# A change to a kernel

A Trainium2 kernel in raw Bass for eight cores. Each change is traced through the code before it is run; then its result is given, and at the end why.

## The inputs

From the reference program:

~~~python
kernel_name = 'mk_sandwich_d1_jaxref_1024_a1d1f6'
def setup_inputs(seed: int = 0):
    np.random.seed(seed)
    _w = jnp.asarray
    def _L0_attn_setup():
        import math
        import jax, jax.numpy as jnp
        import numpy as np
        B, T, E, H, L = (2, 2048, 1024, 16, 1024)
        key = jax.random.key(seed)
        ks = jax.random.split(key, 11)
        w = lambda k, shape: jax.random.normal(k, shape, jnp.float32) * 0.02
        return {'x': jax.random.normal(ks[0], (B, T, E), jnp.float32), 'Wq': w(ks[1], (E, E)), 'bq': jnp.zeros((E,), jnp.float32), 'Wk': w(ks[2], (E, E)), 'bk': jnp.zeros((E,), jnp.float32), 'Wv': w(ks[3], (E, E)), 'bv': jnp.zeros((E,), jnp.float32), 'Wl': w(ks[4], (E, L)), 'bl': jnp.zeros((L,), jnp.float32), 'Wo': w(ks[5], (L, E)), 'bo': jnp.zeros((E,), jnp.float32)}
    _L0_attn_in = _L0_attn_setup()
    def _L0_ffn_setup():
        import jax, jax.numpy as jnp
        import numpy as np
        B, S, D = (8, 4096, 1024)
        E, R, K = (6, 16, 2)
        key = jax.random.key(seed)
        ks = jax.random.split(key, 9)
        sc = 0.02
        return {'x': jax.random.normal(ks[0], (B, S, D), jnp.float32), 'base_W': jax.random.normal(ks[1], (D, D), jnp.float32) * sc, 'base_b': jax.random.normal(ks[2], (D,), jnp.float32) * sc, 'shared_A': jax.random.normal(ks[3], (R, D), jnp.float32) * sc, 'shared_B': jax.random.normal(ks[4], (D, R), jnp.float32) * sc, 'routed_A': jax.random.normal(ks[5], (E, R, D), jnp.float32) * sc, 'routed_B': jax.random.normal(ks[6], (E, D, R), jnp.float32) * sc, 'router_W': jax.random.normal(ks[7], (E, D), jnp.float32) * sc, 'router_b': jax.random.normal(ks[8], (E,), jnp.float32) * sc}
    _L0_ffn_in = _L0_ffn_setup()
    _d = {
        "L0_attn_x": _L0_attn_in["x"],
        "L0_attn_Wq": _L0_attn_in["Wq"],
        "L0_attn_bq": _L0_attn_in["bq"],
        "L0_attn_Wk": _L0_attn_in["Wk"],
        "L0_attn_bk": _L0_attn_in["bk"],
        "L0_attn_Wv": _L0_attn_in["Wv"],
        "L0_attn_bv": _L0_attn_in["bv"],
        "L0_attn_Wl": _L0_attn_in["Wl"],
        "L0_attn_bl": _L0_attn_in["bl"],
        "L0_attn_Wo": _L0_attn_in["Wo"],
        "L0_attn_bo": _L0_attn_in["bo"],
        "L0_ffn_base_W": _L0_ffn_in["base_W"],
        "L0_ffn_base_b": _L0_ffn_in["base_b"],
        "L0_ffn_shared_A": _L0_ffn_in["shared_A"],
        "L0_ffn_shared_B": _L0_ffn_in["shared_B"],
        "L0_ffn_routed_A": _L0_ffn_in["routed_A"],
        "L0_ffn_routed_B": _L0_ffn_in["routed_B"],
        "L0_ffn_router_W": _L0_ffn_in["router_W"],
        "L0_ffn_router_b": _L0_ffn_in["router_b"],
    }
    _x0 = _d["L0_attn_x"]
    _d["L0_attn_x"] = jax.random.normal(jax.random.fold_in(jax.random.key(seed), 1), (16, 2048, 1024), dtype=_x0.dtype)
    del _x0
    return _d
~~~

## The kernel

This version passes the check below. Parts that the changes do not touch are left out, as marked.

~~~python
import numpy as np
import ml_dtypes
from contextlib import ExitStack
import concourse.bass as bass
import concourse.mybir as mybir
from concourse.bass_utils import run_bass_kernel_spmd
F32 = mybir.dt.float32
BF16 = mybir.dt.bfloat16
U32 = mybir.dt.uint32
AF = mybir.ActivationFunctionType
ALU = mybir.AluOpType
NSEQ = 2
T = 2048
D = 1024
NCH = 8
SLT = 512
# ... lines 17 to 20 left out
NT = NSEQ * 16
NSTEP = NSEQ * 8 * 8 * 8
NM = NSTEP // 2
NU = 120
PARTS = {"q": 8, "k": 8, "v0": 8, "v1": 8, "fv": 8, "bo": 8, "z": 8, "y": 9, "h": 1,
# ... lines 26 to 35 left out
def score_end(seq, tq, j):
    return 8 * ((j * 8 + tq) if seq == 0 else (64 + tq * 8 + j)) + 8
class Plan:
# ... lines 39 to 46 left out
        self.due, self.mark = {}, {}
# ... lines 48 to 51 left out
        self.kqn, self.kqslot, self.kqcount = 0, {}, [0] * 4
        self.von, self.voslot, self.vocount = 0, {}, [0] * 4
# ... lines 54 to 58 left out
        self.filler = []
# ... lines 60 to 76 left out
    def later(self, dm, st):
        if self.tail:
            self.emit(st)
        else:
            self.due.setdefault(self.m + dm, []).append(st)
    def tick(self):
        for st in self.due.pop(self.m, []):
            self.emit(st)
    def past(self, name, dm):
        return lambda: self.tail or name in self.mark and self.m >= self.mark[name] + dm
# ... lines 87 to 95 left out
    def emit(self, st):
        kind = st[0]
        if kind in PARTS:
# ... lines 99 to 107 left out
        elif kind == "ln":
            n = len(self.ln_no)
            self.ln_no[st[1:]] = n
            xs = n % (4 if self.front else 2)
            self.xn_slot[st[1:]] = xs
            self.xn_wait[st[1:]] = self.xn_free[xs]
# ... lines 114 to 116 left out
        elif kind == "ln3":
            self.mark["x", st[1]] = self.m
            self.rstd("x", st[1])
        elif kind == "ga":
            self.mark["ga", st[1]] = self.m
            self.gates += 4
        elif kind == "gb":
            self.mark["gb", st[1]] = self.m
# ... lines 125 to 130 stand in the diff
            u = st[1]
            self.u_done.setdefault(u % 8, []).append(self.m)
        self.steps.append(st)
    def group_end(self, key):
        kind = key[0]
        if kind in ("ti", "fv", "v0") or kind == "k" and key[1] == 0:
# ... lines 137 to 144 stand in the diff
                self.k_direct.setdefault(mo, []).append(key)
            else:
                self.kq_slot(key)
# ... lines 148 to 181 left out
    def kq_slot(self, key):
        s = self.kqn % 4
        self.kqn += 1
        self.kqcount[s] += 1
        self.kqslot[key] = (s, self.kqcount[s])
    def parts(self, *key):
        cost = {"h": 8 * NA / 512.0}.get(key[0], 1.0)
        return [(cost, key + (i,), None) for i in range(PARTS[key[0]])]
    def run(self, pieces):
        for _, st, _ in pieces:
            self.emit(st)
    def add(self, st, cost=0.0, ready=None):
        self.filler.append((cost, st, ready))
    @staticmethod
    def held(group, ready):
        return [(group[0][0], group[0][1], ready)] + group[1:]
    @staticmethod
    def within(group, item, at=4):
# ... lines 200 to 239 left out
        for sl in range(3):
# ... lines 241 to 245 left out
        for sl in range(4):
# ... lines 247 to 249 left out
    def head_pair(self, j):
        out = []
        for sl in range(4):
# ... lines 253 to 260 left out
            else:
                out += self.parts("q", 0, sl, j)
            out += self.parts("v0", sl, j)
        return out
# ... lines 265 to 271 stand in the diff
            if sl == 3:
                qs.append([(0.0, ("late", "bw"), None)])
            qs += [self.parts("v1", sl, tt, jh) for tt in range(4) for jh in range(2)]
# ... lines 275 to 284 left out
        filler = self.filler
        self.need = {}
# ... lines 287 to 295 left out
        self.need[1] = len(filler)
        cost0 = lambda: sum(c for c, _, _ in filler)
        whole = cost0() + 6 * 96 + sum(c for b in ones for c, _, _ in b)
# ... lines 299 to 304 stand in the diff
                filler += ones.pop(0)
        self.n_in = len(filler)
        self.total0 = cost0()
    def u_ready(self, n):
        if n >= NT - 2:
            return ("ul", n) in self.mark and self.m >= self.mark["ul", n] + 1
        p = n // 2
        return p in self.u_done and len(self.u_done[p]) == (8 if n < 16 else 1) and self.m >= self.u_done[p][-1] + 1
    def build_second_half(self):
# ... lines 314 to 320 stand in the diff
            filler += parts("bo", h)
        add(("tu", 0, 0), 2.0, past(("l", 0), 2))
        def late(n):
            return n == NT - 4
        def t3_of(n):
            return [(2.0, ("t3", n, 0), past(("x", n), 3))]
# ... lines 327 to 338 left out
        for n in range(NT - 2):
# ... lines 340 to 348 left out
            elif late(n + 1):
                self.at_late = len(filler)
                add(("lu", n + 1), 0.0, u_ready(n + 1))
                add(("lu", n + 2), 0.0, u_ready(n + 2))
            z1 = parts("z", n, 1)
            filler += z1[:4] + (t3_of(n - 1) if n > 0 else []) + z1[4:6]
# ... lines 355 to 360 stand in the diff
                filler += y0[:2] + th_of(n - 2) + y0[2:6] + h + y0[6:] + y1[:4] + (tu if late(n + 1) else [])
            else:
                filler += h
                y1 = []
            filler += y1[4:6]
            add(("ln3", n), 0.0, past(("z", n), 3))
# ... lines 367 to 389 left out
    def build_stream(self):
        filler, n_in = self.filler, self.n_in
# ... lines 392 to 394 left out
        n_all = len(filler)
# ... lines 396 to 398 left out
        def rate_of(m):
# ... lines 400 to 402 left out
            if m < NM - 31:
                return min(max(left, 0.0) / (NM - 31.0 - m), 6.0)
            if m < NM - 15:
                return min(max(left + part2, 0.0) / (NM - 15.0 - m), 6.0)
            return 5.5
# ... lines 408 to 414 stand in the diff
                if n_all - len(filler) > n_in:
                    queued += cost
            self.steps.append(("qk", 2 * m))
# ... lines 418 to 420 left out
            while filler and credit > 0 and (filler[0][2] is None or filler[0][2]()):
                cost, st, _ = filler.pop(0)
# ... lines 423 to 434 left out
    def values(self, g):
        u, s, end, seq, tq, j, half = where(g)
# ... lines 437 to 439 left out
        if seq == 0:
            self.later(1, ("ust", u))
            if tq == 7:
                self.whole_pairs.add(j)
                self.steps.append(("kv", j, tuple(self.k_store.get(j, [])), tuple(self.v_store.get(j, []))))
        elif j == 7 and half is not None:
            self.mark["ul", NT - 2 + half] = self.m
# ... lines 447 to 454 stand in the diff
        filler, emit, parts = self.filler, self.emit, self.parts
        c, d = NT - 2, NT - 1
        def drain(keep, units=1e9):
            while len(filler) > keep and units > 0:
                cost, st, _ = filler.pop(0)
                emit(st)
# ... lines 461 to 484 left out
def build_nc():
    nc = bass.Bass("TRN2", target_bir_lowering=False, detect_race_conditions=False)
    dx = nc.dram_tensor("x", [NSEQ, T, D], F32, kind="ExternalInput").ap()
    dw = {n: nc.dram_tensor(n, [D, D], F32, kind="ExternalInput").ap()
          for n in ("wq", "wkT", "wvT", "wl", "wo", "bwT")}
    dastk = nc.dram_tensor("astk", [D, NA], F32, kind="ExternalInput").ap()
    dbstk = nc.dram_tensor("bstk", [112, D], F32, kind="ExternalInput").ap()
    dbcols = nc.dram_tensor("bcols", [128, 32], F32, kind="ExternalInput").ap()
    drows = nc.dram_tensor("rows", [2, D], F32, kind="ExternalInput").ap()
# ... lines 494 to 502 stand in the diff
        base = (nc.sbuf_base + 31) // 32 * 32
        ctx.enter_context(nc.sbuf_tensor("slab", [128, 212480], mybir.dt.uint8))
        def place(name, off, shape, dt):
            return nc.alloc_sbuf_tensor_at(name, [128] + shape, dt, offset=base + off)
        wq_sb = place("wq_sb", 0, [NCH, D], BF16)
        wkl_sb = place("wkl_sb", 16384, [NCH, D], BF16)
# ... lines 509 to 514 left out
        xfm = [place("xfm%d" % i, X0 + 8192 * i, [NCH, SLT], BF16) for i in range(4)]
        X1 = 147968
        wl_sb = place("wl_sb", X1, [NCH, D], BF16)
        q0_sb = [place("q0_sb%d" % i, 164352 + 4096 * i, [T], BF16) for i in range(2)]
        p_sb = [place("p_sb%d" % i, 172544 + 2048 * i, [1024], BF16) for i in range(4)]
        xst = [place("xst%d" % i, 180736 + 4096 * i, [D], F32) for i in range(3)]
        xn = [place("xn%d" % i, 193024 + 2048 * i, [D], BF16) for i in range(2)]
        xst += [place("xst%d" % (3 + i), 168448 + 4096 * i, [D], F32) for i in range(3)]
        xn += [place("xn%d" % (2 + i), 197120 + 2048 * i, [D], BF16) for i in range(2)]
# ... lines 524 to 529 stand in the diff
        astk = place("astk_sb", X0 + 24576, [NCH, NA], BF16)
        bstk = place("bstk_sb", X0 + 26464, [D], BF16)
        urow = [place("urow%d" % i, X0 + 28544 + 2048 * i, [D], BF16) for i in range(2)]
        wo_sb = place("wo_sb", 0, [NCH, D], BF16)
        bw_sb = place("bw_sb", 16384, [NCH, D], BF16)
        x2 = [place("x2_%d" % i, 32768 + 4096 * i, [D], F32) for i in range(4)]
# ... lines 536 to 551 left out
        bcols = sm("bcols_sb", [32], F32)
# ... lines 553 to 556 left out
        st = {k: [sm("st%s%d" % (k, i), [14], F32) for i in range(4)] for k in "axzy"}
# ... lines 558 to 576 left out
        def new(name):
            return ctx.enter_context(nc.semaphore(name))
        full = [new("full%d" % i) for i in range(8)]
        empt = [new("empty%d" % i) for i in range(8)]
        def filled(key):
            b, n = P.at[key]
            return full[b], n
        def emptied(key):
            b, n = P.at[key]
            return empt[b], n
        scores, exps, values, norms, recips = (new(n) for n in ("scores", "exps", "values", "norms", "recips"))
        xn0_ok, xn1_ok, xn3_ok, xn3_last = (new(n) for n in ("xn0_ok", "xn1_ok", "xn3_ok", "xn3_last"))
        stat = {k: new("stat_" + k) for k in "axzy"}
        aggr = {k: new("aggr_" + k) for k in "axzy"}
        rstd = new("rstd")
        zapp, zsum, yapp, ysum = (new(n) for n in ("zapp", "zsum", "yapp", "ysum"))
        zapp_l, zsum_l, yapp_l, ysum_l = (new(n) for n in ("zapp_l", "zsum_l", "yapp_l", "ysum_l"))
# ... lines 594 to 604 stand in the diff
        q_us = [new("q_us%d" % i) for i in range(2)]
        q_ur = [new("q_ur%d" % i) for i in range(2)]
        q_y = [new("q_y%d" % i) for i in range(2)]
        FRONT_END = ("fb", "v", 1)
        X0_LAST = ("v0", 3, 7)
        IN1_LAST = ("v1", 3, 3, 1)
        ROW2 = {0: 2, 1: 1}
        def xfm_of(seq, sl):
            return sl if seq == 0 else 4 + sl % 2
# ... lines 614 to 624 left out
        def _(t):
# ... lines 626 to 631 left out
            def one(key, i, n, cols, lhs, rhs):
                r = t.matmul(ps(key)[:, 0:cols], lhs, rhs, start=(i == 0), stop=(i == n - 1))
                if i == n - 1:
                    r.then_inc(full[P.at[key][0]], 1)
# ... lines 636 to 641 left out
            for step in P.steps:
                kind, key = step[0], step[:-1]
                if kind == "qk":
                    g = step[1]
                    u, s, _, seq, tq, j, half = where(g)
# ... lines 647 to 652 left out
                    if seq == 0 and tq == 0 and s % 2 == 0:
                        t.wait_ge(*emptied(("k", 0, s // 2, j)))
                    if seq == 0 and tq % 2 == 0 and s == 0:
                        t.wait_ge(*emptied(("q", 0, tq // 2, j)))
                    if seq == 1 and tq == 0 and s == 0:
                        if j in P.k_store:
# ... lines 659 to 666 stand in the diff
                        t.wait_ge(empt[2 * slot], P.front_fills[2 * slot])
                        t.wait_ge(empt[2 * slot + 1], P.front_fills[2 * slot + 1])
                    for ci in range(n):
# ... lines 670 to 675 left out
                    r.then_inc(scores, 1)
                elif kind == "pv":
                    g = step[1]
                    u, s, end, seq, tq, j, half = where(g)
# ... lines 680 to 682 left out
                    if seq == 0 and tq == 0 and s % 2 == 0:
                        t.wait_ge(*emptied(("v0", s // 2, j)))
                    if seq == 1 and tq == 0 and s == 0:
                        if j in P.v_store:
                            t.wait_ge(q_vl[j], 16 * len(v_quads(P.v_store[j])))
                        for kk in P.v_direct.get(j, [])[-2:]:
                            t.wait_ge(*emptied(kk))
# ... lines 690 to 727 left out
                elif kind == "fv":
# ... lines 729 to 734 left out
                    one(key, k, NCH, 512, wvT_sb[:, k, i * 128:(i + 1) * 128], wl_sb[:, k, h * 512:(h + 1) * 512])
                elif kind == "ti":
                    _, seq, tt, _ = step
                    t.wait_ge(*xn_done(seq, tt))
                    wait_bank(key)
                    transposes(key, xn[P.xn_slot[seq, tt]])
# ... lines 741 to 749 stand in the diff
                        wait_bank(key)
                    one(key, k, NCH, SLT, wkl_sb[:, k, mo * 128:(mo + 1) * 128], xfm[xfm_of(seq, sl)][:, k, :])
# ... lines 752 to 766 stand in the diff
                        if sl == 0 and j == 0:
                            for ii in range(NCH):
                                t.wait_ge(*emptied(("fv", ii, 1)))
# ... lines 770 to 800 left out
                elif kind == "z":
                    _, n, h, k = step
                    if k == 0:
                        if h == 0:
                            t.wait_ge(*emptied(("tu", n)))
# ... lines 806 to 815 left out
                elif kind == "h":
                    n = step[1]
                    t.wait_ge(*emptied(("t3", n)))
# ... lines 819 to 828 left out
                elif kind == "y":
                    _, n, h, k = step
                    if k == 0:
                        if h == 0:
                            t.wait_ge(*emptied(("t3", n)))
# ... lines 834 to 836 left out
                    if k == NCH and h == 0:
                        t.wait_ge(*emptied(("th", n)))
# ... lines 839 to 843 left out
        def _(v):
# ... lines 845 to 850 left out
            def leave(key, out, in_):
                v.wait_ge(*filled(key))
                v.tensor_copy(out, in_).then_inc(empt[P.at[key][0]], 1)
            def biased(key, out, col, scale):
                v.wait_ge(*filled(key))
                v.tensor_scalar(out, ps(key), col, scale, ALU.add, ALU.mult).then_inc(empt[P.at[key][0]], 1)
            def stats(kind, n, half, src):
                r = v.bn_stats(st[kind][n % 4][:, 6 * half:6 * half + 6], src)
                if half == 1:
                    r.then_inc(stat[kind], 1)
                    v.wait_ge(stat[kind], n + 1)
                    v.bn_aggr(st[kind][n % 4][:, 12:14], st[kind][n % 4][:, 0:12]).then_inc(aggr[kind], 1)
            v.wait_ge(q_const, 48)
            for step in P.steps:
                kind, key = step[0], step[:-1]
                last = kind in PARTS and step[-1] == PARTS[kind] - 1
                if kind == "pv":
                    g = step[1]
                    u, s, end, seq, tq, j, half = where(g)
# ... lines 870 to 878 left out
                    if seq == 0:
                        o = u0[u % 4][:]
                        if u >= 4:
                            v.wait_ge(q_u0[u % 4], 16 * (u // 4))
                    else:
# ... lines 884 to 887 left out
                        if u == 64:
                            v.wait_ge(*filled(X0_LAST))
# ... lines 890 to 899 left out
                elif kind == "fb":
                    _, n, h, _ = step
                    o = (0 if n == "k" else 8) + 4 * h
                    v.wait_ge(*filled(key))
                    v.tensor_tensor(bklc[:, o:o + 4], ps(key)[:, 0:4], bcols[:, 24 + 4 * h:28 + 4 * h],
                                    ALU.add).then_inc(empt[P.at[key][0]], 1)
# ... lines 906 to 908 left out
                elif kind == "ln":
                    _, seq, tt = step
                    slot, count, _ = P.xslot[seq, tt]
# ... lines 912 to 915 left out
                    v.wait_ge(q_x[slot], 16 * count)
                    stats("a", n, 0, xst[slot][:, 0:512])
                    stats("a", n, 1, xst[slot][:, 512:1024])
                elif kind == "ti" and P.ev[key] == "V":
# ... lines 920 to 925 stand in the diff
                    _, _, sl, mo, _ = step
                    if sl == 0 and mo == 0:
                        v.wait_ge(*emptied(("fb", "k", 1)))
                    biased(key, k_sb[:, mo, sl * SLT:(sl + 1) * SLT], bklc[:, mo:mo + 1], 1.0)
                elif kind == "k" and last and step[1] == 1:
                    _, _, sl, mo, _ = step
                    if key in P.kqslot:
                        s, count = P.kqslot[key]
                        if count > 1:
                            v.wait_ge(q_kq[s], 16 * (count - 1))
                        biased(key, kq[s][:], bklc[:, mo:mo + 1], 1.0)
                    else:
                        v.wait_ge(values, score_end(0, 7, mo))
                        biased(key, k_sb[:, mo, sl * SLT:(sl + 1) * SLT], bklc[:, mo:mo + 1], 1.0)
                elif kind == "q" and last and step[1] == 0:
                    _, _, sl, mo, _ = step
                    if mo == 1 and sl == 0:
                        v.wait_ge(xn0_ok, 16)
# ... lines 944 to 949 stand in the diff
                    if count > 1:
                        v.wait_ge(q_kq[s], 16 * (count - 1))
                    else:
                        v.wait_ge(*filled(P.xn_free[2 + s // 2]))
                    biased(key, kq[s][:], bcols[:, mo:mo + 1], 0.125)
# ... lines 955 to 961 left out
                elif kind == "v1" and last:
# ... lines 963 to 966 left out
                    v.wait_ge(*filled(key))
                    if nd:
                        v.wait_ge(values, score_end(0, 7, jh * 4 + nd - 1))
                        dst = v_sb[:, jh * 4:jh * 4 + nd, tok * 130:(tok + 1) * 130]
                        r = v.tensor_copy(dst.rearrange("p j (h c) -> p j h c", h=2)[:, :, :, 0:64], src[:, 0:nd])
                    if nd < 4:
                        s, count = P.voslot[key]
                        if count > 1:
                            v.wait_ge(q_vo[s], 16 * (count - 1))
# ... lines 976 to 980 left out
                elif kind == "fold_end":
                    for h in range(2):
                        v.wait_ge(*emptied(("fb", "v", h)))
# ... lines 984 to 989 left out
                elif kind == "bo" and last:
# ... lines 991 to 993 left out
                    v.wait_ge(*filled(key))
                    v.tensor_tensor(bo_t[:, h * 512:(h + 1) * 512], ps(key), bo_t[:, h * 512:(h + 1) * 512],
                                    ALU.add).then_inc(empt[P.at[key][0]], 1)
                elif kind == "tu":
                    n = step[1]
                    if n >= 2:
# ... lines 1000 to 1005 stand in the diff
                    if n == 0 and h == 0:
                        for i in range(2):
                            v.wait_ge(*emptied(("bo", i)))
# ... lines 1009 to 1011 left out
                    v.wait_ge(*filled(key))
                    v.tensor_tensor(o, ps(key), bo_t[:, h * 512:(h + 1) * 512],
                                    ALU.add).then_inc(empt[P.at[key][0]], 1)
                    v.wait_ge(*emptied(key))
                    stats("z", n, h, o)
                elif kind == "zadd":
                    i = step[1]
                    slot, count, _ = P.xslot["u", NT - 1]
                    o = x2[(NT - 1) % 4][:, i * 512:(i + 1) * 512]
                    if i == 0:
                        v.wait_ge(q_x[slot], 16 * count)
                    v.wait_ge(zapp_l, i + 1)
                    v.tensor_tensor(o, o, xst[slot][:, i * 512:(i + 1) * 512], ALU.add).then_inc(zsum_l, 1)
# ... lines 1025 to 1031 left out
                elif kind == "t3":
                    n = step[1]
                    if n >= 2:
                        v.wait_ge(*filled(("y", n - 2, 1)))
                    leave(key, x3fm[n % 2][:], psb(key).rearrange("p (c t) -> p c t", c=NCH))
                elif kind == "h":
                    s = step[1] % 2
                    v.wait_ge(*filled(key))
# ... lines 1040 to 1058 left out
                elif kind == "gb":
# ... lines 1060 to 1066 left out
                    if n >= 2:
                        v.wait_ge(*filled(("th", n - 2)))
# ... lines 1069 to 1078 left out
                elif kind == "th":
                    n = step[1]
                    if n >= 2:
                        v.wait_ge(*filled(("y", n - 2, 1)))
                    leave(key, hT[n % 2][0:112, :], psb(key)[0:112, 0:128])
                elif kind == "y" and last:
# ... lines 1085 to 1088 left out
                    v.wait_ge(*filled(key))
                    v.tensor_tensor(o, ps(key), bb_t[:, h * 512:(h + 1) * 512],
                                    ALU.add).then_inc(empt[P.at[key][0]], 1)
                    v.wait_ge(*emptied(key))
                    stats("y", n, h, o)
                elif kind == "yadd":
# ... lines 1095 to 1097 left out
                    v.tensor_tensor(o, o, x2[(NT - 1) % 4][:, i * 512:(i + 1) * 512], ALU.add).then_inc(ysum_l, 1)
        @block.scalar
        def _(a):
            def leave(key, out, in_):
                a.wait_ge(*filled(key))
# ... lines 1103 to 1109 left out
            for step in P.steps:
                kind, key = step[0], step[:-1]
                last = kind in PARTS and step[-1] == PARTS[kind] - 1
                if kind == "qk":
                    g = step[1]
                    a.wait_ge(scores, g + 1)
# ... lines 1116 to 1124 left out
                elif kind == "ln" and step[1] == 0:
                    _, seq, tt = step
                    n, slot = P.ln_no[seq, tt], P.xslot[seq, tt][0]
                    if P.xn_wait[seq, tt]:
                        a.wait_ge(*filled(P.xn_wait[seq, tt]))
# ... lines 1130 to 1136 left out
                elif kind == "k" and last and step[1] == 0 and P.ev[key] == "S":
                    _, _, sl, mo, _ = step
                    a.wait_ge(*emptied(("fb", "k", mo // 4)))
                    a.wait_ge(*filled(key))
# ... lines 1141 to 1149 left out
                elif kind == "ln3" and step[1] == NT - 1:
                    n = NT - 1
                    a.wait_ge(*filled(("t3", n - 2)))
# ... lines 1153 to 1163 left out
        def _(g):
            def rstd_of(kind, n):
                s_, r_, c = st[kind][n % 4], rs[kind][n % 4], 3 * P.rs_no[kind, n]
                g.wait_ge(aggr[kind], n + 1)
                g.tensor_scalar(r_[:, 0:1], s_[:, 13:14], EPS, None, ALU.add).then_inc(rstd, 1)
# ... lines 1169 to 1172 left out
            def apply(kind, n, out, src, done):
                r_ = rs[kind][n % 4]
                g.wait_ge(rstd, 3 * P.rs_no[kind, n])
                g.tensor_scalar(out, src, r_[:, 1:2], r_[:, 2:3], ALU.mult, ALU.add).then_inc(done, 1)
            for k in range(NCH):
                g.dma_start(out=wkT_sb[:, k, :], in_=dw["wkT"][k * 128:(k + 1) * 128, :]).then_inc(q_row[k], 16)
                g.dma_start(out=wl_sb[:, k, 0:512], in_=dw["wl"][k * 128:(k + 1) * 128, 0:512]).then_inc(q_row[k], 16)
            for k in range(NCH):
                g.dma_start(out=wl_sb[:, k, 512:D],
                            in_=dw["wl"][k * 128:(k + 1) * 128, 512:D]).then_inc(q_row[NCH + k], 16)
# ... lines 1183 to 1186 left out
            for h, sem in enumerate((q_wq0, q_wq1)):
# ... lines 1188 to 1193 left out
            for step in P.steps:
                kind, key = step[0], step[:-1]
                last = kind in PARTS and step[-1] == PARTS[kind] - 1
                if kind == "ln":
# ... lines 1198 to 1200 left out
                    if seq == 1:
                        g.wait_ge(*filled(P.xn_wait[seq, tt]))
                        apply("a", n, xn[P.xn_slot[seq, tt]][:], xst[slot][:], xn1_ok)
                elif kind == "fold_end":
                    g.wait_ge(*filled(FRONT_END))
# ... lines 1206 to 1212 stand in the diff
                elif kind == "late":
                    g.wait_ge(*filled(("k", 1, 3, 7)))
                    g.dma_start(out=bw_sb[:], in_=wsrc("bwT")).then_inc(q_bw, 16)
                elif kind == "z" and last and step[2] == 1:
                    n = step[1]
                    slot, count, _ = P.xslot["u", n]
                    rstd_of("z", n)
                    if n < NT - 1:
                        apply("z", n, x2[n % 4][:], x2[n % 4][:], zapp)
                        g.wait_ge(zapp, n + 1)
                        g.wait_ge(q_x[slot], 16 * count)
                        g.tensor_tensor(x2[n % 4][:], x2[n % 4][:], xst[slot][:], ALU.add).then_inc(zsum, 1)
                elif kind == "ln3":
                    n = step[1]
                    rstd_of("x", n)
                    if n < NT - 1:
                        if n >= 2:
                            g.wait_ge(*filled(("t3", n - 2)))
# ... lines 1231 to 1236 left out
                elif kind == "ysum":
# ... lines 1238 to 1241 left out
                    g.tensor_tensor(y_sb[n % 2][:], y_sb[n % 2][:], x2[n % 4][:], ALU.add).then_inc(ysum, 1)
        @block.sync
        def _(y):
            y.dma_start(out=identb[:], in_=didb).then_inc(q_const, 16)
            y.dma_start(out=bcols[:], in_=dbcols).then_inc(q_const, 16)
            y.dma_start(out=small[:], in_=dsm).then_inc(q_const, 16)
            y.wait_ge(q_wvTa, 16)
            def load_x(key, seq, tt):
                slot, _, old = P.xslot[key]
                if old is not None and old[0] == "xn":
                    y.wait_ge(*xn_done(*old[1]))
# ... lines 1253 to 1277 stand in the diff
                    y.wait_ge(*emptied(key))
                    y.dma_start(out=k_scr[mo, :, sl * SLT:(sl + 1) * SLT], in_=kq[s][:]).then_inc(q_kq[s], 16)
                elif kind == "v1" and last and key in P.voslot:
                    _, sl, tt, jh, _ = step
                    nd, s = P.direct[key], P.voslot[key][0]
                    y.wait_ge(*emptied(key))
                    y.dma_start(out=v_scr[jh * 4 + nd:jh * 4 + 4, :, sl * 4 + tt, :].rearrange("j p c -> p j c"),
# ... lines 1285 to 1290 stand in the diff
                    _, j, ks, vs = step
                    y.wait_ge(values, score_end(0, 7, j))
                    for kk in ks:
                        s, count = P.kqslot[kk]
                        y.wait_ge(q_kq[s], 16 * count)
                        sl = kk[2]
                        y.dma_start(out=k_sb[:, j, sl * SLT:(sl + 1) * SLT],
                                    in_=k_scr[j, :, sl * SLT:(sl + 1) * SLT]).then_inc(q_kl[j], 16)
                    for quad in v_quads(vs):
                        t0, n = quad[0][0], len(quad)
                        assert [tok for tok, _ in quad] == list(range(t0, t0 + n))
                        for _, kk in quad:
                            s, count = P.voslot[kk]
                            y.wait_ge(q_vo[s], 16 * count)
# ... lines 1305 to 1314 stand in the diff
                    y.wait_ge(norms, u + 1)
                    y.dma_start(out=u_scr[0, 2 * tq:2 * tq + 2, :, j * 128:(j + 1) * 128].rearrange("t p c -> p t c"),
                                in_=u0[u % 4][:]).then_inc(q_u0[u % 4], 16)
# ... lines 1318 to 1322 left out
                elif kind == "lu":
                    n = step[1]
                    p = n // 2
                    if n == 0:
                        y.wait_ge(*filled(IN1_LAST))
                    if n >= 2:
                        y.wait_ge(*filled(("tu", n - 2)))
                    if n < 16:
                        y.wait_ge(q_u0[p % 4], 16 * ((56 + p) // 4 + 1))
# ... lines 1332 to 1351 left out
def _prep(inp):
# ... lines 1353 to 1372 left out
    bcols = np.zeros((128, 32), np.float32)
# ... lines 1374 to 1393 left out
~~~

## The check

Each version is built for the chip and then run in the instruction-level simulator with its race detector on. The run must end, and the outputs must be finite and agree with the reference within bounds. A version can fail by a data race, a semaphore race, a deadlock, NaN or inf, wrong values, a read of memory that it has not written, or a refusal by the build. The simulator fills memory that was never written with NaN and refuses most reads of bytes that still belong to an earlier tile.

## Change 1, to the kernel above

~~~diff
--- before.py
+++ after.py
@@ -125,6 +125,8 @@
             self.gates += 4
         elif kind == "ffn0":
             self.gates += 4
+        elif kind == "wl":
+            self.mark[st] = self.m
         elif kind == "lu":
             self.mark["l", st[1]] = self.m
         elif kind == "ust":
@@ -137,8 +139,15 @@
             self.ev[key] = self.evict_engine()
         if kind == "ti":
             self.xn_free[self.xn_slot[key[1:]]] = key
+        elif kind == "q" and key[1:3] == (1, 0):
+            self.kq_slot(key)
         elif kind == "q" and key[1] == 1:
-            self.kq_slot(key)
+            _, _, sl, mo = key
+            if mo < NCH - 1:
+                self.later(1, ("wl", sl, mo + 1))
+            elif sl < 3:
+                self.later(1, ("xl", sl + 1))
+                self.later(1, ("wl", sl + 1, 0))
         elif kind == "k" and key[1] == 1:
             _, _, sl, mo = key
             if mo in self.whole_pairs:
@@ -265,7 +274,7 @@
     def build_first_half(self):
         ones = []
         for sl in range(4):
-            qs = [self.parts("q", 1, sl, mo) for mo in range(NCH)]
+            qs = [self.parts("q", 1, 0, mo) for mo in range(NCH)] if sl == 0 else [[(0.0, ("xs", sl), None)]]
             if sl == 3:
                 qs.append([(0.0, ("late", "wo"), None)])
             qs += [self.parts("k", 1, sl, mo) for mo in range(NCH)]
@@ -299,6 +308,8 @@
         for j in range(2, 8):
             filler += self.head_pair(j)
             self.need[j] = len(filler)
+            if j == 2:
+                self.add(("ws",))
             if j == 7:
                 self.add(("x0_end",))
             while ones and (j == 7 or cost0() < whole * j / 8.0):
@@ -314,7 +325,20 @@
         filler, add, parts, past, held = self.filler, self.add, self.parts, self.past, self.held
         def u_ready(n):
             return lambda: self.u_ready(n)
+        late_q = [(sl, mo) for sl in range(1, 4) for mo in range(NCH)]
+        self.q_need = {}
+        def q_of():
+            if not late_q:
+                return
+            sl, mo = late_q.pop(0)
+            slot_free = NM // 2 + 64 * (sl - 1) + 1
+            group = parts("q", 1, sl, mo)
+            filler.extend(held(group, lambda: self.m >= slot_free and self.past(("wl", sl, mo), 2)()))
+            if mo == NCH - 1:
+                self.q_need[NM // 2 + 64 * sl] = len(filler)
         add(("ffn0",))
+        add(("xl", 1))
+        add(("wl", 1, 0))
         add(("lu", 0), 0.0, u_ready(0))
         add(("lu", 1), 0.0, u_ready(1))
         for h in range(2):
@@ -355,6 +379,9 @@
             if n > 1:
                 gates(n - 2, 1)
             filler += z1[6:]
+            q_of()
+            if n % 4 == 2:
+                q_of()
             h = h_of(n - 1) if n > 0 else []
             if n > 1:
                 y0, y1 = y_of(n - 2, 0), y_of(n - 2, 1)
@@ -408,7 +435,8 @@
         for m in range(NM):
             self.m = m
             self.tick()
-            while m % 32 == 0 and n_all - len(filler) < (n_in if m == NM // 2 else self.need.get(m // 32, 0)):
+            while m % 32 == 0 and n_all - len(filler) < (n_in if m == NM // 2 else self.need.get(
+                    m // 32, self.q_need.get(m, 0))):
                 cost, st, _ = filler.pop(0)
                 self.emit(st)
                 credit -= cost
@@ -447,8 +475,6 @@
         elif j == 7:
             self.steps.append(("usb", 8 + tq))
             self.u_done[8 + tq] = [self.m]
-            if tq % 2 == 1 and tq // 2 + 2 < 4:
-                self.later(2, ("ldq", tq // 2 + 2))
     def build_last(self):
         self.tail = True
         self.ring, self.rn = list(range(8)), 0
@@ -494,9 +520,11 @@
     dsm = nc.dram_tensor("small", [128, 16], F32, kind="ExternalInput").ap()
     didb = nc.dram_tensor("identbf", [128, 128], BF16, kind="ExternalInput").ap()
     dout = nc.dram_tensor("out", [NSEQ, T, D], F32, kind="ExternalOutput").ap()
-    q_scr = nc.dram_tensor("q_scr", [4, 128, NCH, SLT], BF16, kind="Internal").ap()
+    q_scr = nc.dram_tensor("q_scr", [128, NCH, SLT], BF16, kind="Internal").ap()
     k_scr = nc.dram_tensor("k_scr", [NCH, 128, T], BF16, kind="Internal").ap()
     u_scr = nc.dram_tensor("u_scr", [NSEQ, 16, 128, D], BF16, kind="Internal").ap()
+    w_scr = nc.dram_tensor("w_scr", [NCH, 128, NCH, 128], BF16, kind="Internal").ap()
+    x_scr = nc.dram_tensor("x_scr", [4, 128, NCH, SLT], BF16, kind="Internal").ap()
     v_scr = nc.dram_tensor("v_scr", [NCH, 128, 16, 130], BF16, kind="Internal").ap()
     P = Plan()
     with ExitStack() as ctx:
@@ -524,6 +552,8 @@
         kq = [place("kq%d" % i, 197120 + 1024 * i, [SLT], BF16) for i in range(4)]
         vout = [place("vout%d" % i, 201216 + 1056 * i, [4, 130], BF16) for i in range(4)]
         u0 = [place("u0_%d" % i, 205440 + 512 * i, [2, 128], BF16) for i in range(4)]
+        xq = place("xq", 197120, [NCH, SLT], BF16)
+        wqb = place("wqb", 205312, [NCH, 128], BF16)
         xfm += [place("xfm%d" % (4 + i), X1 + 8192 * i, [NCH, SLT], BF16) for i in range(2)]
         u_sb = [place("u_sb%d" % i, X0 + 4096 * i, [2, D], BF16) for i in range(2)]
         q_sb = [place("q_sb%d" % i, X0 + 8192 + 8192 * i, [NCH, SLT], BF16) for i in range(2)]
@@ -594,11 +624,13 @@
         ones_ok, bvlb_ok, gate_v, gate_e, hm_ok = (new(n) for n in ("ones_ok", "bvlb_ok", "gate_v", "gate_e", "hm_ok"))
         q_const, q_bkv, q_wvTa, q_wvTb, q_wq0, q_wq1, q_wo, q_bw, q_lora, q_rows = (
             new("q_" + n) for n in ("const", "bkv", "wvTa", "wvTb", "wq0", "wq1", "wo", "bw", "lora", "rows"))
+        q_ws, q_xl, q_wl = (new("q_" + n) for n in ("ws", "xl", "wl"))
+        q_xs = [None] + [new("q_xs%d" % i) for i in range(1, 4)]
         q_row = [new("q_row%d" % i) for i in range(2 * NCH)]
         q_x = [new("q_x%d" % i) for i in range(6)]
         q_kq = [new("q_kq%d" % i) for i in range(4)]
         q_vo = [new("q_vo%d" % i) for i in range(4)]
-        q_ql = [new("q_ql%d" % i) for i in range(2)]
+        q_ql = new("q_ql")
         q_kl = [new("q_kl%d" % i) for i in range(NCH)]
         q_vl = [new("q_vl%d" % i) for i in range(NCH)]
         q_u0 = [new("q_u0_%d" % i) for i in range(4)]
@@ -659,8 +691,11 @@
                             t.wait_ge(q_kl[j], 16 * len(P.k_store[j]))
                         for kk in P.k_direct.get(j, []):
                             t.wait_ge(*emptied(kk))
-                    if seq == 1 and tq % 2 == 0 and j == 0 and s == 0:
-                        t.wait_ge(q_ql[(tq // 2) % 2], 16 * (tq // 4 + 1))
+                    if seq == 1 and tq == 0 and j == 0 and s == 0:
+                        t.wait_ge(q_ql, 16)
+                    if seq == 1 and tq in (2, 4, 6) and j == 0 and s == 0:
+                        for mo in range(NCH):
+                            t.wait_ge(*emptied(("q", 1, tq // 2, mo)))
                     if g >= 2:
                         t.wait_ge(exps, g - 1)
                     else:
@@ -741,9 +776,9 @@
                 elif kind == "k":
                     _, seq, sl, mo, k = step
                     if k == 0:
-                        if seq == 0 and mo == 0:
+                        if mo == 0 and (seq == 0 or sl > 0):
                             for tt in range(4):
-                                t.wait_ge(*emptied(("ti", 0, 4 * sl + tt)))
+                                t.wait_ge(*emptied(("ti", seq, 4 * sl + tt)))
                         if (seq, sl, mo) == (0, 0, 0):
                             for i in range(NCH):
                                 t.wait_ge(*emptied(("fk", 1, i)))
@@ -752,15 +787,22 @@
                 elif kind == "q":
                     _, seq, sl, mo, k = step
                     if k == 0:
-                        if seq == 1 and mo == 0:
+                        if seq == 1 and mo == 0 and sl == 0:
                             for tt in range(4):
-                                t.wait_ge(*emptied(("ti", 1, 4 * sl + tt)))
+                                t.wait_ge(*emptied(("ti", 1, tt)))
+                        if seq == 1 and sl > 0:
+                            if mo == 0:
+                                t.wait_ge(q_xl, 16 * sl)
+                            t.wait_ge(q_wl, 16 * (NCH * (sl - 1) + mo + 1))
                         if seq == 0 and sl == 0 and mo == 0:
                             t.wait_ge(q_wq0, 16)
                         if (seq, sl, mo) == (1, 0, 4):
                             t.wait_ge(q_wq1, 16)
                         wait_bank(key)
-                    one(key, k, NCH, SLT, wq_sb[:, k, mo * 128:(mo + 1) * 128], xfm[xfm_of(seq, sl)][:, k, :])
+                    if seq == 1 and sl > 0:
+                        one(key, k, NCH, SLT, wqb[:, k, :], xq[:, k, :])
+                    else:
+                        one(key, k, NCH, SLT, wq_sb[:, k, mo * 128:(mo + 1) * 128], xfm[xfm_of(seq, sl)][:, k, :])
                 elif kind == "v0":
                     _, sl, j, i = step
                     if i == 0:
@@ -920,6 +962,8 @@
                     _, seq, tt, _ = step
                     if seq == 1 and tt % 4 == 0:
                         v.wait_ge(*filled(FRONT_END if tt < 8 else ("v1", tt // 4 - 2, 3, 1)))
+                    if seq == 1 and tt == 12:
+                        v.wait_ge(q_xs[1], 16)
                     leave(key, xfm[xfm_of(seq, tt // 4)][:, :, (tt % 4) * 128:(tt % 4 + 1) * 128],
                           psb(key).rearrange("p (c t) -> p c t", c=NCH))
                 elif kind == "k" and last and step[1] == 0 and P.ev[key] == "V":
@@ -944,6 +988,13 @@
                     if mo > 1:
                         v.wait_ge(scores, score_end(0, 2 * sl + 1, mo - 2))
                     biased(key, q0_sb[mo % 2][:, sl * SLT:(sl + 1) * SLT], bcols[:, mo:mo + 1], 0.125)
+                elif kind == "q" and last and step[2] > 0:
+                    _, _, sl, mo, _ = step
+                    if mo == 0 and sl == 1:
+                        v.wait_ge(*filled(X0_LAST))
+                    elif mo == 0:
+                        v.wait_ge(scores, score_end(1, 2 * (sl - 2) + 1, 7))
+                    biased(key, q_sb[sl % 2][:, mo, :], bcols[:, mo:mo + 1], 0.125)
                 elif kind == "q" and last:
                     _, _, sl, mo, _ = step
                     s, count = P.kqslot[key]
@@ -1000,6 +1051,7 @@
                         v.wait_ge(*filled(("z", n - 2, 1)))
                     else:
                         v.wait_ge(*filled(IN1_LAST))
+                        v.wait_ge(q_xs[3], 16)
                     leave(key, ut[n % 2][:], psb(key).rearrange("p (c t) -> p c t", c=NCH))
                 elif kind == "z" and last:
                     _, n, h, _ = step
@@ -1206,7 +1258,10 @@
                     g.memset(v_sb[:, 4:8, :].rearrange("p j (t c) -> p j t c", c=65)[:, :, :, 64:65],
                              1.0).then_inc(ones_ok, 1)
                 elif kind == "late" and step[1] == "wo":
-                    g.wait_ge(*filled(("q", 1, 3, 7)))
+                    g.wait_ge(*filled(("q", 1, 0, 7)))
+                    g.wait_ge(*filled(("q", 0, 3, 7)))
+                    g.wait_ge(*filled(X0_LAST))
+                    g.wait_ge(q_ws, 16)
                     g.dma_start(out=wo_sb[:], in_=wsrc("wo")).then_inc(q_wo, 16)
                     g.dma_start(out=astk[:], in_=dastk.rearrange("(k p) o -> p k o", p=128)).then_inc(q_lora, 16)
                     g.dma_start(out=bstk[0:112, :], in_=dbstk).then_inc(q_lora, 16)
@@ -1253,25 +1308,16 @@
                 elif old is not None:
                     y.wait_ge(zsum, old[1] + 1)
                 y.dma_start(out=xst[slot][:], in_=dx[seq, tt * 128:(tt + 1) * 128, :]).then_inc(q_x[slot], 16)
-            def load_q(sl):
-                if sl < 2:
-                    y.wait_ge(*filled(X0_LAST))
-                else:
-                    y.wait_ge(scores, score_end(1, 2 * (sl - 2) + 1, 7))
-                for s in range(4):
-                    y.wait_ge(q_kq[s], 16 * max(P.kqslot["q", 1, sl, mo][1] for mo in range(NCH)
-                                                if P.kqslot["q", 1, sl, mo][0] == s))
-                y.dma_start(out=q_sb[sl % 2][:], in_=q_scr[sl]).then_inc(q_ql[sl % 2], 16)
             for step in P.steps:
                 kind, key = step[0], step[:-1]
                 last = kind in PARTS and step[-1] == PARTS[kind] - 1
                 if kind == "px":
                     load_x(step[1:], step[1], step[2])
-                elif kind == "q" and last and step[1] == 1:
+                elif kind == "q" and last and step[1:3] == (1, 0):
                     _, _, sl, mo, _ = step
                     s = P.kqslot[key][0]
                     y.wait_ge(*emptied(key))
-                    y.dma_start(out=q_scr[sl, :, mo, :], in_=kq[s][:]).then_inc(q_kq[s], 16)
+                    y.dma_start(out=q_scr[:, mo, :], in_=kq[s][:]).then_inc(q_kq[s], 16)
                 elif kind == "k" and last and key in P.kqslot:
                     _, _, sl, mo, _ = step
                     s = P.kqslot[key][0]
@@ -1285,6 +1331,7 @@
                                 in_=vout[s][:, nd:4, :]).then_inc(q_vo[s], 16)
                 elif kind == "rows":
                     y.wait_ge(*filled(("v1", 2, 3, 1)))
+                    y.wait_ge(q_xs[2], 16)
                     for i, dst in enumerate((bo_t, bb_t)):
                         y.dma_start(out=dst[:], in_=drows[i:i + 1, :].to_broadcast([128, D])).then_inc(q_rows, 16)
                 elif kind == "kv":
@@ -1305,10 +1352,43 @@
                         y.dma_start(out=v_sb[:, j, t0 * 130:(t0 + n) * 130],
                                     in_=v_scr[j, :, t0:t0 + n].rearrange("p t c -> p (t c)")).then_inc(q_vl[j], 16)
                 elif kind == "x0_end":
-                    load_q(0)
-                    load_q(1)
-                elif kind == "ldq":
-                    load_q(step[1])
+                    y.wait_ge(*filled(X0_LAST))
+                    for mo in range(4, NCH):
+                        s, count = P.kqslot["q", 1, 0, mo]
+                        y.wait_ge(q_kq[s], 16 * count)
+                    y.dma_start(out=q_sb[0][:], in_=q_scr).then_inc(q_ql, 16)
+                elif kind == "ws":
+                    y.wait_ge(q_wq0, 16)
+                    y.wait_ge(q_wq1, 16)
+                    y.dma_start(out=w_scr.rearrange("m p k c -> p k m c"),
+                                in_=wq_sb[:].rearrange("p k (m c) -> p k m c", c=128)).then_inc(q_ws, 16)
+                elif kind == "xs":
+                    sl = step[1]
+                    for tt in range(4):
+                        y.wait_ge(*emptied(("ti", 1, 4 * sl + tt)))
+                    y.dma_start(out=x_scr[sl], in_=xfm[xfm_of(1, sl)][:]).then_inc(q_xs[sl], 16)
+                elif kind == "xl":
+                    sl = step[1]
+                    if sl == 1:
+                        for i in range(4):
+                            y.wait_ge(q_kq[i], 16 * P.kqcount[i])
+                            y.wait_ge(q_vo[i], 16 * P.vocount[i])
+                        y.wait_ge(q_xs[1], 16)
+                    else:
+                        y.wait_ge(q_xs[sl], 16)
+                        y.wait_ge(*filled(("q", 1, sl - 1, 7)))
+                    y.dma_start(out=xq[:], in_=x_scr[sl]).then_inc(q_xl, 16)
+                elif kind == "wl":
+                    _, sl, mo = step
+                    if (sl, mo) == (1, 0):
+                        y.wait_ge(q_ws, 16)
+                        for i in range(4):
+                            y.wait_ge(q_u0[i], 16 * 16)
+                    elif mo == 0:
+                        y.wait_ge(*filled(("q", 1, sl - 1, 7)))
+                    else:
+                        y.wait_ge(*filled(("q", 1, sl, mo - 1)))
+                    y.dma_start(out=wqb[:], in_=w_scr[mo]).then_inc(q_wl, 16)
                 elif kind == "ust":
                     u = step[1]
                     _, _, _, _, tq, j, _ = where(8 * u)
~~~

### Trace

1. Hunks in order.
 - emit marks `("wl", sl, mo)`.
 - group_end sends only q(1,0,·) through `kq_slot`; later q groups schedule `wl` and `xl` by `later(1, …)`.
 - The first half drops q(1,1..3) and puts in `xs`; `ws` goes after head pair 2.
 - The second half adds `xl 1`, `wl 1 0`, held q groups and `q_need`; the forced pop consults `q_need`.
 - `ldq` is gone.
 - DRAM: `q_scr` shrinks; `w_scr`, `x_scr` are new.
 - SBUF: `xq` at 197120, `wqb` at 205312.
 - Semaphores: `q_ws`, `q_xl`, `q_wl`, `q_xs[1..3]`, and a single `q_ql`.
 - Tensor, vector, gpsimd and sync waits follow.

2. Placement. `xq` is 8*512*2 = 8192 bytes: [197120, 205312). It covers kq (to 201216) and vout up to 205312. `wqb` is 2048 bytes: [205312, 207360). It covers the last 128 bytes of vout3 (which ends at 205440) and u0_0 to most of u0_3 (206976 to 207488). Old readers of these bytes are the DMA stores on `q_kq`, `q_vo`, `q_u0`. `xl` with sl 1 waits `q_kq[i], 16 * P.kqcount[i]` and `q_vo[i], 16 * P.vocount[i]`, so kq and vout are drained. `wl 1 0` follows it on the same queue and waits `q_u0[i], 16 * 16`. Units u = 0..63 over four slots give 16 stores a slot, 256, so the count is right. Buffers in the left-out placement lines cannot be judged.

3. Reuse of `xq` and `wqb`. Does a reload overwrite weights under a matmul? `wl sl mo` waits `filled(("q", 1, sl, mo - 1))`, incremented by the last matmul of that group; `wl sl 0` and `xl sl` wait on q(1, sl-1, 7). Values: q(1,1,0) waits q_wl 16, q(1,1,7) 128, q(1,2,0) 144, q(1,3,7) 384. Each load is issued after the group that consumed the previous one, so no two loads share the semaphore in flight. `q_xl` waits 16, 32, 48 likewise. This closes for both data and semaphore races; the Trainium skill's DMA page warns about two in-flight DMAs on one semaphore, which does not occur here.

4. DRAM scratch. `w_scr` is written by `ws` after q_wq0 and q_wq1, and read after `q_ws` 16. `x_scr[sl]` is written by `xs` after four emptied("ti",1,·) and read after `q_xs[sl]`. `q_scr` is loaded after mo 4..7; these are the second use of each kq slot, whose vector write waits the first store, so mo 0..3 are covered. The `w_scr` rearrangement keeps partitions first on the SBUF side, as the SBUF rule asks, and c is contiguous on both sides.

5. xfm slots read by `xs`. xfm[5] (sl 1) is rewritten from tt 12, and vector waits `q_xs[1]`. xfm[4] (sl 2) gives way to the row tiles, which wait `q_xs[2]`. The first `tu` waits `q_xs[3]`. `wo_sb` over wq waits q(1,0,7), q(0,3,7) and `q_ws`; `astk` in x0's slice 3 waits X0_LAST. These close.

6. q_sb. q(1,1) goes to q_sb[1] after X0_LAST. q(1,2) goes to q_sb[0] after score_end(1,1,7) = 8*(64+8+7)+8 = 640, which is 512 + 128, so tq 0 and 1 are done with it. The consumer at tq 2 starts at g = 640, m = 320, and `q_need[NM // 2 + 64 * sl]` for sl 1 is 320. The plan therefore emits the eight groups first. Calls of `q_of`: one per n in 0..29 plus seven at n % 4 == 2, 37 against 24 groups, so all are placed. A forced pop may put q matmuls before their `wl` step, but those sit on different engines and the load's own wait needs only earlier groups; these waits alone make no cycle.

7. First new `wl` against the order of sync. The line `add(("wl", 1, 0))` carries no ready function. On sync it waits `q_u0[i], 16 * 16`. For i = 3 the sixteenth increment comes from the store of u = 63, which is also a sync instruction, from `("ust", 63)`. Does ust 63 come earlier in P.steps? Unit 63 is g = 504..511, scored at m = 252..255. Its values need exp(511), and qk 511 is the second score of m = 255. `values` then calls `self.later(1, ("ust", u))`, which emits at the tick of the next m. If the values of g = 511 are taken one pair after the scores, at m = 256, ust 63 comes at the tick of m = 257. The lines placing `values` in the loop are left out, but a lag is what four p_sb slots and the `exps, g - 1` wait suggest.

8. When is `wl 1 0` emitted? At m = 256 the forced loop pops until n_in items are out. The next filler items are ffn0, `xl 1`, `wl 1 0`, all of cost 0 and ready None. The loop `while filler and credit > 0 and (filler[0][2] is None or …)` emits them as soon as credit is positive, in m = 256 or earlier. The first-half rate lines are left out; `total0` is stored, which fits a rate that finishes the first half near m = 256. With new credit for m = 256, the three go out then. Only a credit still negative at m = 256, or values taken in the same m as their scores, would put ust 63 first.

9. Consequence. Sync runs `wl 1 0` before ust 63: q_u0[3] stands at most at 240, the wait asks 256, and the only missing increment lies behind the wait on the same in-order instruction stream. Sync stops; tensor then waits for ever at q(1,1,0) on q_wl 16. By contrast `lu` has `u_ready(n)`, which for n < 16 demands eight recorded `ust` emissions plus one m; the new entry has no such guard. The other first-half waits in `xl 1` are safe, since all k, q(1,0,·) and v1 groups lie before n_in.

10. Remaining places. `late wo` waits q(0,3,7) and X0_LAST on gpsimd; it comes after `xs 3`, whose ti steps need the slice-3 applies, so no printed line closes a loop. `ws` blocks sync until q_wq1, whose load is issued before gpsimd's step loop.

11. Weighing. Memory orders, counts and addresses check out as printed. The one fault is the unguarded `wl 1 0`, which likely precedes ust 63 on sync and never gets its 256. It rests on the hidden credit and values lines, so it is probable rather than certain. The forecast is a hang.

Verdict before the run: it deadlocks (chance of passing: 36 in 100).

### Result

The version deadlocked.

~~~text
DeadlockException: Deadlock detected!
simulate(): machine quiescent with 5 timeline(s) still parked — deadlock:
  Core 0: SP waits for an instruction of its own.
  Core 0: SP is stuck at I-27100 (EventSemaphore, just before kernel.py:1391): q_u0_1 (Sem211) is 240 and must be >= 256. SP I-27110 (DMACopy, kernel.py:1396) would add 16, but comes 10 instructions after this wait, on the same engine.
  Core 0: PE is stuck at I-9947 (EventSemaphore, just before kernel.py:671): q_ur0 (Sem216) is 0 and must be >= 16. SP I-27106 (DMACopy, kernel.py:1415) would add 16, but comes 6 instructions after I-27100, where SP is stuck; 14 more instructions would add to it.
  Core 0: PL is stuck at I-25771 (EventSemaphore, just before kernel.py:1220): aggr_z (Sem131) is 0 and must be >= 1. DVE I-20840 (BNStatsAggregate, kernel.py:904) would add 1, but comes 22 instructions after I-20818, where DVE is stuck; 31 more instructions would add to it.
  Core 0: DVE is stuck at I-20818 (EventSemaphore, just before kernel.py:895): full7 (Sem107) is 95 and must be >= 96. PE I-9956 (Matmult, kernel.py:671) would add 1, but comes 9 instructions after I-9947, where PE is stuck; 121 more instructions would add to it.
  Core 0: ACT is stuck at I-24368 (EventSemaphore, just before kernel.py:1168): scores (Sem116) is 504 and must be >= 505. PE I-9977 (Matmult, kernel.py:708) would add 1, but comes 30 instructions after I-9947, where PE is stuck; 519 more instructions would add to it.
~~~

## Trying a fix

Steps 7 to 9 found it: `wl 1 0` at kernel.py:1391 precedes a `ust` store on SP. The short slot is `q_u0_1`, 240 of 256, with I-27110 ten instructions behind; PE starves on `q_ur0`. Queueing the load behind `ust 63` supplies the order without holding `lu`.

~~~diff
--- before.py
+++ after.py
@@ -339,5 +339,4 @@
         add(("ffn0",))
         add(("xl", 1))
-        add(("wl", 1, 0))
         add(("lu", 0), 0.0, u_ready(0))
         add(("lu", 1), 0.0, u_ready(1))
@@ -470,4 +469,6 @@
             if tq == 7:
                 self.whole_pairs.add(j)
+                if j == 7:
+                    self.later(1, ("wl", 1, 0))
                 self.steps.append(("kv", j, tuple(self.k_store.get(j, [])), tuple(self.v_store.get(j, []))))
         elif j == 7 and half is not None:
~~~

`ust 63` and `wl 1 0` enter the same due list in that order, so all four counts can reach 256. `xl 1` likely still precedes them. The new risk is timing: q(1,1,·) starts a few m later, and forced pops at m = 320 could queue q groups before their weight loads, with an `lu` between them. The slack looks sufficient, though most second-half waits were never exercised by the failed run. Chance of passing: 77 in 100.

The patched version deadlocked.

~~~text
DeadlockException: Deadlock detected!
simulate(): machine quiescent with 5 timeline(s) still parked — deadlock:
  Core 0: DVE waits for an instruction of its own.
  Core 0: DVE is stuck at I-23081 (EventSemaphore, just before kernel.py:905): stat_z (Sem127) is 31 and must be >= 32. DVE I-23086 (BNStats, kernel.py:901) would add 1, but comes 5 instructions after this wait, on the same engine.
  Core 0: SP is stuck at I-27414 (EventSemaphore, just before kernel.py:1423): ysum (Sem137) is 28 and must be >= 29. PL I-26684 (TensorTensor, kernel.py:1298) would add 1, but comes 35 instructions after I-26649, where PL is stuck; 2 more instructions would add to it.
[cut]
~~~

### A second try, on top of the first

The first fault is gone; a second one now shows in the tail. DVE waits for `stat_z` 32, the count for n = 31, and holds 31. Every wait for a smaller n passed, so the missing add, five instructions later, belongs to tile 30: z(30,1) was emitted after z(31,1). The message is cut after SP's `ysum` line. Change 1 adds 24 q groups, 192 units, to the second half. By count, z, y, q, bo, transposes and h up to `at_late` come to about 1260 units, while `min(..., 6.0)` admits at most 225 * 6 = 1350, less while q groups are held. Likely a backlog passes NM - 31, and the left-out tail, with bounded drains, reaches z(31,1) first. A repair must let both planned rates rise, so that the work ends at NM - 31 and NM - 15 as the two divisors intend.

~~~diff
--- before.py
+++ after.py
@@ -428,7 +428,7 @@
             left = part1 - queued
             if m < NM - 31:
-                return min(max(left, 0.0) / (NM - 31.0 - m), 6.0)
+                return min(max(left, 0.0) / (NM - 31.0 - m), 8.0)
             if m < NM - 15:
-                return min(max(left + part2, 0.0) / (NM - 15.0 - m), 6.0)
+                return min(max(left + part2, 0.0) / (NM - 15.0 - m), 8.0)
             return 5.5
         for m in range(NM):
~~~

The divisors set the rate, so a cap of 8.0 acts only where the work would otherwise fall behind; the last fifteen m keep 5.5 and the tail should find the leftover it was written for. Waits and addresses stay as they were. The risk is that ready functions, not credit, make the backlog, or that the left-out tail orders z(30,1) by something else. The credit and drain lines are not printed, so this stays uncertain. Chance of passing: 50 in 100.

The patched version passed the check.

The pass confirms both patches together; the patched version was not run on a chip. The second message already showed SP past the first cycle; the raised caps were not run without the first patch. The first patch queues `wl 1 0` behind `ust 63`. The second changes only the pacing and adds no rule that orders z(30,1) before z(31,1). "A repair must let both planned rates rise" is too strict: an order that emits the second halves of `z` in ascending n would also do. The backlog account guesses at left-out lines. "Every wait for a smaller n passed" is false: tile 30's own wait follows the missing add. Still unguarded is the order of `xl 1` before `wl 1 0`: `wqb` covers 112 bytes of vout3, and of the two steps only `xl 1` waits for `q_vo`; the `kv` steps ahead of `wl 1 0` wait for it too.

## Why change 1 failed

An SP wait for a count must stand behind each SP store whose increment that count needs. The rule comes from SP's single in-order stream. Before the change no `wl` step asked for these final counts, and the `lu` steps were held by `u_ready`.

The second fault has the same form on DVE. `stats` waits for n + 1 on one shared `stat_z`, so the second halves of `z` must be emitted in ascending n. Nothing printed enforces that between stream and tail; it probably rests on how much filler is left when the tail begins. The pass with both caps at 8.0 fits a backlog left by the added `q` groups, though the tail's lines are left out and the run does not show the backlog itself.

A chip would hang as well: each engine runs its own instruction stream, and the Trainium skill's hang page names unsatisfiable semaphore waits as a cause.

The trace in hindsight. The forecast was right. Steps 7 to 9 decided the first fault: an unguarded `wl 1 0` ahead of the last `ust` steps on SP.

Step 9 looked only at `q_u0[3]`. The stores of u = 61, 62 and 63 were all still to come, and the first unmet wait is slot 1 at 240.

Step 9: "tensor then waits for ever at q(1,1,0) on q_wl 16" is false; PE stops at `q_ur0`, 0 of 16.

Step 2: "last 128 bytes of vout3 (which ends at 205440)" is false. It starts at 204384 and holds 1040 bytes, ending at 205424, so 112 overlap.

Step 8: "With new credit for m = 256, the three go out then" is false. PE parks at the `q_ur0` wait ahead of the scores of g = 504, which belong to m = 252, and `wl 1 0` is queued before the `lu` and `tu` steps behind that wait. The three were therefore emitted before m = 252.

Step 11: "The one fault is the unguarded `wl 1 0`" did not hold. With that mended, the run deadlocked on the order of z(30,1) and z(31,1). Step 6 counted that all 24 groups are placed, but the trace did not weigh their 192 units against the rate caps.

Steps 7 and 8 rested on left-out values and rate lines; the first message settles the order. Step 5 rested on left-out placements.

To carry over. When a step that waits for a count is put into a planner's queue, check that every increment which the count needs from the same engine is emitted earlier. Secure that with a readiness condition, or by queueing the step behind the last of them. When work is moved into a paced phase, also check that the rate caps still let it finish before any tail whose order depends on it.
